# Binarised convolution and involution on raw semaphores: small-tensor zeroing and the selection matrices that build the span weights

A Trainium2 kernel in raw Bass, reviewed for correctness before it was run.

## The reference

~~~python
import numpy as np
import jax
import jax.numpy as jnp
def _softmax(x, axis=-1):
    return jax.nn.softmax(x, axis=axis)
def _gelu(x):
    return jax.nn.gelu(x, approximate=True)
def _silu(x):
    return jax.nn.silu(x)
def _sigmoid(x):
    return jax.nn.sigmoid(x)
def _layernorm(x, axis=-1, eps=1e-05):
    m = jnp.mean(x, axis=axis, keepdims=True)
    v = jnp.var(x, axis=axis, keepdims=True)
    return (x - m) / jnp.sqrt(v + eps)
def _scatter_add(tgt, idx, src, axis=0):
    return tgt.at[idx].add(src)
def _segment_sum(src, seg, n):
    return jax.ops.segment_sum(src, seg, n)
kernel_name = 'mk_conv_preact_d2_conv_nchw256_r4_8675ad'
def setup_inputs(seed: int=0):
    np.random.seed(seed)
    _w = jnp.asarray
    def _rec_inputs():
        import jax
        import jax.numpy as jnp
        _gk = jax.random.key(seed)
        x = -0.0002091 + 1 * jax.random.normal(jax.random.fold_in(_gk, 1), (32, 64, 56, 56), jnp.float32)
        return x
    x = _rec_inputs()
    def _L0_conv_setup():
        import jax, jax.numpy as jnp
        import numpy as np
        OUT_CH = 64
        IN_CH = 64
        K = 3
        STRIDE = 1
        PAD = 1
        key = jax.random.key(seed)
        k_x, k_w, k_s = jax.random.split(key, 3)
        x = jax.random.normal(k_x, (32, IN_CH, 56, 56), dtype=jnp.float32)
        weight = jax.random.normal(k_w, (OUT_CH, IN_CH, K, K), dtype=jnp.float32) * 0.05
        scale = jnp.full((OUT_CH,), 0.001, dtype=jnp.float32)
        return {'x': x, 'weight': weight, 'scale': scale}
    _L0_conv_all = _L0_conv_setup()
    _L0_conv_in = {k: v for k, v in _L0_conv_all.items() if k in ('weight', 'scale')}
    del _L0_conv_all
    def _L1_conv_setup():
        import jax, jax.numpy as jnp
        import numpy as np
        K = 7
        G = 16
        P = K // 2
        EPS = 1e-05
        def _weight_norm(v, g):
            return v * (g / jnp.linalg.norm(v, axis=1))[:, None]
        key = jax.random.key(seed)
        ks = jax.random.split(key, 4)
        B, C, H, W = (8, 64, 16, 16)
        CR = C // 4
        KKG = K * K * G
        return {'x': jax.random.normal(ks[0], (B, C, H, W), jnp.float32), 'v_reduce': jax.random.normal(ks[1], (CR, C), jnp.float32) * 0.05, 'g_reduce': jnp.ones((CR,), jnp.float32), 'b_reduce': jnp.zeros((CR,), jnp.float32), 'bn_gamma': jnp.ones((CR,), jnp.float32), 'bn_beta': jnp.zeros((CR,), jnp.float32), 'bn_mean': jnp.zeros((CR,), jnp.float32), 'bn_var': jnp.ones((CR,), jnp.float32), 'v_span': jax.random.normal(ks[2], (KKG, CR), jnp.float32) * 0.05, 'g_span': jnp.ones((KKG,), jnp.float32), 'b_span': jnp.zeros((KKG,), jnp.float32)}
    _L1_conv_all = _L1_conv_setup()
    _L1_conv_in = {k: v for k, v in _L1_conv_all.items() if k in ('v_reduce', 'g_reduce', 'b_reduce', 'bn_gamma', 'bn_beta', 'bn_mean', 'bn_var', 'v_span', 'g_span', 'b_span')}
    del _L1_conv_all
    return {'x': x, 'L0_conv_weight': _L0_conv_in['weight'], 'L0_conv_scale': _L0_conv_in['scale'], 'L1_conv_v_reduce': _L1_conv_in['v_reduce'], 'L1_conv_g_reduce': _L1_conv_in['g_reduce'], 'L1_conv_b_reduce': _L1_conv_in['b_reduce'], 'L1_conv_bn_gamma': _L1_conv_in['bn_gamma'], 'L1_conv_bn_beta': _L1_conv_in['bn_beta'], 'L1_conv_bn_mean': _L1_conv_in['bn_mean'], 'L1_conv_bn_var': _L1_conv_in['bn_var'], 'L1_conv_v_span': _L1_conv_in['v_span'], 'L1_conv_g_span': _L1_conv_in['g_span'], 'L1_conv_b_span': _L1_conv_in['b_span']}
def reference(x, L0_conv_weight, L0_conv_scale, L1_conv_v_reduce, L1_conv_g_reduce, L1_conv_b_reduce, L1_conv_bn_gamma, L1_conv_bn_beta, L1_conv_bn_mean, L1_conv_bn_var, L1_conv_v_span, L1_conv_g_span, L1_conv_b_span):
    import jax
    import jax.numpy as jnp
    def _L0_conv_ref(x, weight, scale):
        import jax, jax.numpy as jnp
        import numpy as np
        OUT_CH = 64
        IN_CH = 64
        K = 3
        STRIDE = 1
        PAD = 1
        xb = jnp.sign(x)
        wb = jnp.sign(weight)
        y = jax.lax.conv_general_dilated(xb, wb, window_strides=(STRIDE, STRIDE), padding=[(PAD, PAD), (PAD, PAD)], rhs_dilation=(1, 1), dimension_numbers=('NCHW', 'OIHW', 'NCHW'))
        return y * scale[None, :, None, None]
    def _L1_conv_ref(x, v_reduce, g_reduce, b_reduce, bn_gamma, bn_beta, bn_mean, bn_var, v_span, g_span, b_span):
        import jax, jax.numpy as jnp
        import numpy as np
        K = 7
        G = 16
        P = K // 2
        EPS = 1e-05
        def _weight_norm(v, g):
            return v * (g / jnp.linalg.norm(v, axis=1))[:, None]
        B, C, H, W = x.shape
        D = C // G
        w_r = _weight_norm(v_reduce, g_reduce)
        r = jnp.einsum('oc,bchw->bohw', w_r, x) + b_reduce[:, None, None]
        scale = (bn_gamma / jnp.sqrt(bn_var + EPS))[:, None, None]
        r = jax.nn.relu((r - bn_mean[:, None, None]) * scale + bn_beta[:, None, None])
        w_s = _weight_norm(v_span, g_span)
        ker = jnp.einsum('oc,bchw->bohw', w_s, r) + b_span[:, None, None]
        ker = ker.reshape(B, K, K, G, H, W).transpose(0, 3, 1, 2, 4, 5)
        ker = ker.reshape(B, G, K * K, H, W)
        xp = jnp.pad(x, ((0, 0), (0, 0), (P, P), (P, P)))
        xp = xp.reshape(B, G, D, H + 2 * P, W + 2 * P)
        out = jnp.zeros((B, G, D, H, W), x.dtype)
        for ki in range(K):
            for kj in range(K):
                out = out + xp[:, :, :, ki:ki + H, kj:kj + W] * ker[:, :, ki * K + kj][:, :, None]
        return out.reshape(B, C, H, W)
    def _gn(v, G=32, eps=1e-05):
        B_, C_, H_, W_ = v.shape
        g = v.reshape(B_, G, C_ // G, H_, W_)
        m = jnp.mean(g, axis=(2, 3, 4), keepdims=True)
        s = jnp.var(g, axis=(2, 3, 4), keepdims=True)
        return ((g - m) / jnp.sqrt(s + eps)).reshape(v.shape)
    def _ln_c(v, eps=1e-06):
        m = jnp.mean(v, axis=1, keepdims=True)
        s = jnp.var(v, axis=1, keepdims=True)
        return (v - m) / jnp.sqrt(s + eps)
    def _ln_t(v, eps=1e-05):
        m = jnp.mean(v, axis=-1, keepdims=True)
        s = jnp.var(v, axis=-1, keepdims=True)
        return (v - m) / jnp.sqrt(s + eps)
    def _to_tokens(v):
        B_, C_, H_, W_ = v.shape
        return v.reshape(B_, C_, H_ * W_).transpose(0, 2, 1)
    def _from_tokens(t, like):
        B_, C_, H_, W_ = like.shape
        return t.transpose(0, 2, 1).reshape(B_, C_, H_, W_)
    x = x + _L0_conv_ref(_gn(x), L0_conv_weight, L0_conv_scale)
    x = x + _L1_conv_ref(_gn(x), L1_conv_v_reduce, L1_conv_g_reduce, L1_conv_b_reduce, L1_conv_bn_gamma, L1_conv_bn_beta, L1_conv_bn_mean, L1_conv_bn_var, L1_conv_v_span, L1_conv_g_span, L1_conv_b_span)
    return x
_drawn_inputs = setup_inputs
def setup_inputs(seed=0):
    import zlib
    import numpy as np
    out = dict(_drawn_inputs(seed))
    spreads = {'L0_conv_scale': (0.0010000000474974513, 0.2),
     'L1_conv_g_reduce': (1.0, 0.2),
     'L1_conv_b_reduce': (0.0, 0.1),
     'L1_conv_bn_gamma': (1.0, 0.2),
     'L1_conv_bn_beta': (0.0, 0.1),
     'L1_conv_bn_mean': (0.0, 0.1),
     'L1_conv_bn_var': (1.0, 0.2),
     'L1_conv_g_span': (1.0, 0.2),
     'L1_conv_b_span': (0.0, 0.1)}
    factors = {}
    for name, (base, spread) in spreads.items():
        noise = np.random.default_rng([zlib.crc32(name.encode()), seed]).standard_normal(out[name].shape)
        drawn = base * np.exp(spread * noise) if base else spread * noise
        out[name] = jnp.asarray(drawn.astype(out[name].dtype))
    for name, factor in factors.items():
        out[name] = (out[name] * factor).astype(out[name].dtype)
    return out
~~~

## The kernel before

This version failed with a data race:

~~~text
RaceCondition: Single-core race (core 0)
WRITE(small) without proper synchronization with prior op WRITE(small) which is Pool instruction #9, but this WRITE is only synchronized with Pool instructions through #4.
Prior Instruction I-2889 :  PL Memset out=[dt.uint32@small_set:[[64, 128], [1, 64]]] mode=Const constant=0  update:S[zeroed]++1
Current Instruction I-22749 : DVE TensorReduce wait:S[part_ready]>=4 out=[dt.float32@small_set:[[64, 128], [1, 1]]] in=[dt.float32@rowsums_set:[[56, 128], [1, 56]]] op=AluOpType.add axis=AxisListType.X  update:S[sum_ready]++1
~~~

~~~python
from contextlib import ExitStack
import concourse.bass as bass
from concourse import mybir
F32 = mybir.dt.float32
F16 = mybir.dt.float16
BF16 = mybir.dt.bfloat16
U32 = mybir.dt.uint32
ALU = mybir.AluOpType
ACT = mybir.ActivationFunctionType
AX = mybir.AxisListType
B, C, H, W = 32, 64, 56, 56
PAIRS = B // 2
HW = H * W
GROUPS, GC = 16, 4
O = 16
HALVES, OH = 2, 8
K, PAD = 7, 3
TAPS = K * K
PY, PX = 4, 2
POS = PY * PX
IY, IX = PY + K - 1, PX + K - 1
HI = IY * IX
LOW1 = 48
STACK_ROWS = (128, 112)
JY, JX = H // PY, 4
J = JY * JX
E = W // (PX * JX)
N = J * 8
GP = GROUPS // 2
ORDER = (0, 2, 4, 6, 1, 3, 5, 7)
UNITS = E * GP
CY, XW = 32, 64
COLS = 2 * XW
PART = 2 * CY * C
CR = 8
CHUNKS = H // CR
CW = CR * W
XS, WS = 256.0, 1024.0
EPS = 1e-5
TINY = 1e-30
C_ID, C_SEL = 0, 128
C_G = C_SEL + POS * 256
C_E = C_G + 128
C_R = C_E + 48
C_M = C_R + 256
C_N = C_M + 2
P_SCALE, P_G, P_B, P_GAMMA, P_BETA, P_MEAN, P_VAR, P_VT = range(8)
P_ROW = P_VT + O
P_CONV = P_ROW + C
P_N = P_CONV + 9 * C
FIRST_LOADS, LOADS, ZEROS = 16 * 3, 16 * 6, 5
XLOAD, STORE = 16 * 8, 16 * 8
PATCHLOAD = 16 * 15
DWRITE = 16 * 2
SPREAD = 16 * 16
STAT0_AT = 4
CONV_AT = {8: 0, 10: 1, 12: 2, 16: 3}
OUT1_AT = {17: 0, 18: 1}
STAT1_AT, STAT2_AT = 20, 22
T_AT = {26: 0, 28: 1, 32: 2, 33: 3}
RED_AT = {34: 0, 36: 1}
OUT0_AT = {42: 0, 44: 1}
ARRANGE1_AT, ARRANGE0_AT = 13, 41
SUMS_B, BIAS, SUMS_A = 3, (5, 6), 7
def turns(pairs):
    order = [("conv", 0, k) for k in range(4)] + [("sel", 0, k) for k in range(4)]
    order += [("t", 0, k) for k in range(4)] + [("red", 0, k) for k in range(2)]
    for p in range(pairs):
        for n in range(UNITS):
            order.append(("unit", p, n))
            if p + 1 < pairs and n in CONV_AT:
                order.append(("conv", p + 1, CONV_AT[n]))
            if p > 0 and n in OUT1_AT:
                order.append(("out", p - 1, 2 + OUT1_AT[n]))
            if p + 1 < pairs and n in T_AT:
                order.append(("t", p + 1, T_AT[n]))
            if p + 1 < pairs and n in RED_AT:
                order.append(("red", p + 1, RED_AT[n]))
            if n in OUT0_AT:
                order.append(("out", p, OUT0_AT[n]))
    return order + [("out", pairs - 1, 2), ("out", pairs - 1, 3)]
def build(nc, x, consts, params, span, gb_all, out, pairs=PAIRS):
    xv = x.rearrange("(p b) (g c) h w -> p b c g (h w)", b=2, c=GC)
    ov = out.rearrange("(p b) (g c) h w -> p b c g (h w)", b=2, c=GC)
    TURNS = turns(pairs)
    TURN = {t: i for i, t in enumerate(TURNS)}
    EALL = pairs * E
    with ExitStack() as ctx:
        def sb(name, shape, dt=F32):
            return ctx.enter_context(nc.sbuf_tensor(name, shape, dt))
        def sem(name):
            return ctx.enter_context(nc.semaphore(name))
        X = sb("patches", [128, 2, 2, J * 128], F16)
        wspan = sb("wspan", [128, 2, GROUPS, HALVES, 64], F16)
        wbias = sb("wbias", [128, 2, GROUPS, 32], F16)
        xs = sb("xs", [128, 3, HW])
        xn = sb("xn", [128, CY * COLS])
        parts = sb("parts", [128, 2, PART], F16)
        sgn = sb("sgn", [128, H + 2, W + 2], BF16)
        R = sb("relu", [128, 2, HALVES, 2 * HW // POS])
        rsum = sb("rsum", [128, PX, 2 * HW // POS])
        prod = sb("prod", [128, 2, HALVES, N])
        folded = sb("folded", [128, 8, N])
        osb = sb("osb", [128, N])
        U = sb("rows", [128, GROUPS, JY, 8])
        V = sb("blocks", [128, JY, GROUPS, 8])
        ident = sb("ident", [128, 128])
        gmat = sb("gmat", [128, 128])
        esum = sb("esum", [128, 48])
        back = sb("back", [128, 2, 128])
        convw = sb("convw", [128, 9, 128], BF16)
        wred = sb("wred", [128, 2, 32])
        mask = sb("mask", [128, 2])
        scale = sb("scale", [128, 1])
        red_scale = sb("red_scale", [128, 1])
        red_bias = sb("red_bias", [128, 1])
        alpha = sb("alpha", [128, 1])
        sm = sb("small", [128, 64])
        rowsums = sb("rowsums", [128, H])
        bn = sb("bn", [128, CHUNKS, 6])
        mv = sb("mv", [128, 2])
        Ybank = [ctx.enter_context(nc.psum_tensor(f"ybank{i}", [128, 2, 512], F32)) for i in range(3)]
        Obank = ctx.enter_context(nc.psum_tensor("obank", [128, 512], F32))
        Mbank = ctx.enter_context(nc.psum_tensor("mbank", [128, 512], F32))
        D = nc.dram_tensor("parts_dram", (2, 2, 128, PART), F16, kind="Internal").ap()
        G = nc.dram_tensor("sums_dram", (2, 128, N), F32, kind="Internal").ap()
        first_loaded = sem("first_loaded")
        setup_loaded = sem("setup_loaded")
        zeroed = sem("zeroed")
        setup_sqrt_in = sem("setup_sqrt_in")
        setup_sqrt_out = sem("setup_sqrt_out")
        convw_ready = sem("convw_ready")
        taps_ready = sem("taps_ready")
        sel_ready = sem("sel_ready")
        sel_read = sem("sel_read")
        bsel_ready = sem("bsel_ready")
        bsel_read = sem("bsel_read")
        chain = sem("chain")
        x_loaded = sem("x_loaded")
        stored = sem("stored")
        part_ready = sem("part_ready")
        sum_ready = sem("sum_ready")
        stat_ready = sem("stat_ready")
        stat_read = sem("stat_read")
        nmean_ready = sem("nmean_ready")
        sgn_ready = sem("sgn_ready")
        conv_ready = sem("conv_ready")
        conv_added = sem("conv_added")
        stats_ready = sem("stats_ready")
        var_ready = sem("var_ready")
        std_ready = sem("std_ready")
        affine_ready = sem("affine_ready")
        xn_ready = sem("xn_ready")
        t_ready = sem("t_ready")
        high_done = sem("high_done")
        low_done = sem("low_done")
        d_written = sem("d_written")
        patches_in = [sem("patches_in0"), sem("patches_in1")]
        r_ready = sem("r_ready")
        r_done = sem("r_done")
        r_spread = sem("r_spread")
        y_ready = sem("y_ready")
        prod_done = sem("prod_done")
        fold_done = sem("fold_done")
        osum_done = sem("osum_done")
        o_read = sem("o_read")
        sums_written = sem("sums_written")
        rows_in = sem("rows_in")
        arranged = sem("arranged")
        out_ready = sem("out_ready")
        out_added = sem("out_added")
        def bank(kind, p, k):
            return Ybank[TURN[kind, p, k] % 3]
        def read_by(kind, p, k):
            return {"unit": (prod_done, UNITS * p + k + 1), "conv": (conv_added, 4 * p + k + 1),
                    "sel": (sel_read, k + 1), "t": (low_done, 4 * p + k + 1), "red": (r_done, 2 * p + k + 1),
                    "out": (out_added, 4 * p + k + 1)}[kind]
        def image(p):
            return xs[:, p % 3, :].rearrange("p (h w) -> p h w", w=W)
        xn4 = xn[:].rearrange("p (cy x y) -> p cy x y", x=XW, y=2)
        Ev = parts[:].rearrange("m l (y h c) -> m l y h c", y=2, c=128)
        def by_chunk(k):
            return range(2 * k, min(2 * k + 2, CHUNKS))
        tmp = X[:].rearrange("p a b n -> p (a b n)").bitcast(F32)
        tmp16 = X[:].rearrange("p a b n -> p (a b n)")
        t_sel = tmp[0:TAPS, 0:POS * 256]
        t_span = tmp[0:TAPS, 2048:2048 + GROUPS * (O + 2)]
        t_gb = tmp[:, 2560:2560 + 2 * TAPS * GROUPS]
        t_par = tmp[:, 5376:5376 + P_N]
        t_sq = tmp[0:TAPS, 6272:6528]
        t_ss = tmp[0:TAPS, 6528:6544]
        t_rt = tmp[0:TAPS, 6560:6576]
        t_rs = tmp[0:TAPS, 6592:6608]
        t_u = tmp[0:TAPS, 6624:6640]
        t_w = tmp[0:TAPS, 6656:6912]
        t_b = tmp[0:TAPS, 6912:6928]
        t_row = tmp[:, 6944:6944 + C]
        t_sel16 = tmp16[0:TAPS, 16384:16384 + POS * 256].rearrange("t (p s n) -> t p s n", s=2, n=128)
        t_w16 = tmp16[0:TAPS, 18432:18432 + 512].rearrange("t (l n) -> t l n", l=2)
        t_b16 = tmp16[0:TAPS, 19200:19232].rearrange("t (l n) -> t l n", l=2)
        def col(i):
            return sm[:, i:i + 1]
        (S_SUM, S_NMEAN, S_GM, S_D, S_T, S_VE, S_SD, S_Y, S_U, S_RS, S_NB) = range(11)
        def cols(i, n):
            return sm[:, i:i + n]
        s_squares, s_roots, s_inverse, s_scratch = cols(20, 2), cols(22, 2), cols(24, 2), cols(26, 2)
        block = ctx.enter_context(nc.Block())
        @block.sync
        def _(sp):
            def load(p):
                for b in range(2):
                    for c in range(GC):
                        sp.dma_start(xs[4 * b + c:128:8, p % 3, :], xv[p][b][c]).then_inc(x_loaded, 16)
            def store(p):
                sp.wait_ge(out_added, 4 * (p + 1))
                for b in range(2):
                    for c in range(GC):
                        sp.dma_start(ov[p][b][c], xs[4 * b + c:128:8, p % 3, :]).then_inc(stored, 16)
            def parts_out(p):
                sp.wait_ge(low_done, 4 * (p + 1))
                if p > 0:
                    sp.wait_ge(d_written, DWRITE * p)
                for l in range(2):
                    sp.dma_start(D[p % 2, l], parts[:, l, :]).then_inc(d_written, 16)
            def patches(e):
                p, s = e // E, e % 2
                if e == 0:
                    sp.wait_ge(bsel_read, 2)
                    sp.wait_ge(sel_read, 4)
                    sp.wait_ge(convw_ready, 2)
                if e >= 2:
                    sp.wait_ge(y_ready, GP * (e - 1))
                    sp.wait_ge(patches_in[s], PATCHLOAD * (e // 2))
                sp.wait_ge(d_written, DWRITE * (p + 1))
                rows = [(0, a, 16 * a, 0) for a in range(5)] + [(1, a, HI + 16 * a, 0) for a in range(3)]
                rows += [(0, a, 16 * a, 1) for a in range(5)] + [(1, a, HI + 16 * (a - 3), 1) for a in range(3, 5)]
                for l, a, row, stack in rows:
                    first = ((p % 2) * 2 + l) * 128 * CY * 128 + 4 * JX * (e % E) * CY * 128
                    src = bass.AP(tensor=D.tensor, offset=first + (a % 2) * (CY // 2) * 128 + (a // 2) * 128,
                                  ap=[[CY * 128, 16], [4 * CY * 128, JX], [1, JY * 128]])
                    sp.dma_start(X[row:row + 16, s, stack, :], src).then_inc(patches_in[s], 16)
            def rows(e):
                p, eo = e // E, e % E % 4
                group = 2 * p + (e % E) // 4
                sp.wait_ge(sums_written, 16 * (e + 1))
                if group > 0:
                    sp.wait_ge(arranged, group)
                if e > 0:
                    sp.wait_ge(rows_in, 16 * e)
                src = bass.AP(tensor=G.tensor, offset=(e % 2) * 128 * N, ap=[[JY * 8, 32], [8 * N, 16], [1, JY * 8]])
                sp.dma_start(U[32 * eo:32 * eo + 32].rearrange("m g y n -> m g (y n)"), src).then_inc(rows_in, 16)
            sp.dma_start(gmat[:], consts[:, C_G:C_E]).then_inc(first_loaded, 16)
            sp.dma_start(t_par, params).then_inc(first_loaded, 16)
            sp.dma_start(mask[:], consts[:, C_M:C_N]).then_inc(first_loaded, 16)
            load(0)
            for dst, src in ((t_span, span), (t_gb, gb_all.broadcast_to((128, 2 * TAPS * GROUPS))),
                             (t_sel, consts[0:TAPS, C_SEL:C_G]), (ident[:], consts[:, C_ID:C_ID + 128]),
                             (esum[:], consts[:, C_E:C_R]),
                             (back[:].rearrange("p a b -> p (a b)"), consts[:, C_R:C_M])):
                sp.dma_start(dst, src).then_inc(setup_loaded, 16)
            sp.wait_ge(x_loaded, XLOAD)
            if pairs > 1:
                load(1)
            parts_out(0)
            patches(0)
            for p in range(pairs):
                for s in range(E):
                    e = E * p + s
                    if e + 1 < EALL:
                        patches(e + 1)
                    if s == 4 and p + 1 < pairs:
                        parts_out(p + 1)
                    if e > 0:
                        rows(e - 1)
                    if s == 2 and p > 0:
                        store(p - 1)
                    if s == 3 and p + 2 < pairs:
                        if p > 0:
                            sp.wait_ge(stored, STORE * p)
                        sp.wait_ge(x_loaded, XLOAD * (p + 2))
                        load(p + 2)
            rows(EALL - 1)
            store(pairs - 1)
            sp.wait_ge(stored, STORE * pairs)
        @block.gpsimd
        def _(pool):
            pool.memset(sgn[:].rearrange("p h w -> p (h w)").bitcast(U32), 0).then_inc(zeroed, 1)
            pool.memset(xn[:].bitcast(U32), 0).then_inc(zeroed, 1)
            pool.memset(wbias[:].rearrange("p a b c -> p (a b c)").bitcast(U32), 0).then_inc(zeroed, 1)
            pool.memset(wred[:].rearrange("p a b -> p (a b)").bitcast(U32), 0).then_inc(zeroed, 1)
            pool.memset(sm[:].bitcast(U32), 0).then_inc(zeroed, 1)
            for u in range(UNITS * pairs):
                pool.wait_ge(prod_done, u + 1)
                if u >= 8:
                    pool.wait_ge(osum_done, (u - 8) // 4 + 1)
                pool.tensor_tensor(folded[:, u % 8, :], prod[:, u % 2, 0, :], prod[:, u % 2, 1, :],
                                   ALU.add).then_inc(fold_done, 1)
        @block.scalar
        def _(act):
            act.wait_ge(first_loaded, FIRST_LOADS)
            for b in range(2):
                act.activation(convw[:].rearrange("p t (g b c) -> p t g b c", b=2, c=GC)[:, :, :, b, :],
                               t_par[:, P_CONV:P_N].rearrange("p (t g c) -> p t g c", t=9, c=GC),
                               ACT.Sign, scale=mask[:, b:b + 1]).then_inc(convw_ready, 1)
            def setup_roots():
                act.wait_ge(setup_sqrt_in, 1)
                act.activation(t_rt, t_ss, ACT.Sqrt).then_inc(setup_sqrt_out, 1)
                act.activation(s_roots, s_squares, ACT.Sqrt).then_inc(setup_sqrt_out, 1)
            def sign(p):
                act.wait_ge(nmean_ready, p + 1)
                if p > 0:
                    act.wait_ge(conv_ready, 4 * p)
                act.activation(sgn[:, 1:H + 1, 1:W + 1], image(p), ACT.Sign,
                               bias=col(S_NMEAN)).then_inc(sgn_ready, 1)
            def root(p):
                act.wait_ge(var_ready, p + 1)
                act.activation(col(S_SD), col(S_VE), ACT.Sqrt).then_inc(std_ready, 1)
            def normalize(p):
                act.wait_ge(affine_ready, p + 1)
                rows2 = image(p).rearrange("p (k y) w -> p k y w", y=2)
                for y in range(2):
                    act.activation(xn4[:, 1 + y:1 + y + H // 2, PAD:PAD + W, 1 - y], rows2[:, :, y, :], ACT.Identity,
                                   bias=col(S_NB), scale=col(S_RS)).then_inc(xn_ready, 1)
            def high(p, k):
                act.wait_ge(t_ready, 4 * p + k + 1)
                if p > 0:
                    act.wait_ge(d_written, DWRITE * p)
                act.activation(Ev[:, 0, :, 4 * k:4 * k + 4, :].rearrange("m y h c -> m y (h c)"),
                               bank("t", p, k)[:], ACT.Copy).then_inc(high_done, 1)
            def relu(p, k):
                act.wait_ge(r_ready, 2 * p + k + 1)
                if p > 0:
                    act.wait_ge(r_spread, SPREAD * p)
                act.activation(rsum[:, k, :].rearrange("m (n b) -> m b n", b=2),
                               bank("red", p, k)[:, :, 0:HW // POS],
                               ACT.Relu, bias=red_bias[:], scale=red_scale[:]).then_inc(r_done, 1)
            def spread(p):
                act.wait_ge(r_done, 2 * (p + 1))
                if p >= 2:
                    act.wait_ge(prod_done, UNITS * (p - 1))
                for t in range(2):
                    for dy in range(PY):
                        for h in range(HALVES):
                            act.dma_start(R[64 * t + 16 * dy:64 * t + 16 * dy + 16, p % 2, h, :],
                                          rsum[32 * dy + OH * h:32 * dy + OH * h + OH].rearrange("o x n -> o (x n)")
                                          ).then_inc(r_spread, 16)
            def gather(e):
                act.wait_ge(osum_done, 2 * (e + 1))
                if e > 0:
                    act.wait_ge(sums_written, 16 * e)
                act.activation(osb[:], Obank[:, 0:N], ACT.Copy, scale=alpha[:]).then_inc(o_read, 1)
                act.wait_ge(o_read, e + 1)
                if e >= 2:
                    act.wait_ge(rows_in, 16 * (e - 1))
                act.dma_start(G[e % 2], osb[:]).then_inc(sums_written, 16)
            def arrange(group):
                p, rows = group // 2, (128, 96)[group % 2]
                act.wait_ge(rows_in, 16 * (E * p + (4, 7)[group % 2]))
                if group > 0:
                    act.wait_ge(out_ready, 2 * group)
                act.activation(V[0:rows].rearrange("m y g n -> m g y n"), U[0:rows], ACT.Copy).then_inc(arranged, 1)
            act.wait_ge(zeroed, ZEROS)
            sign(0)
            setup_roots()
            root(0)
            normalize(0)
            for k in range(4):
                high(0, k)
            act.wait_ge(taps_ready, 1)
            for k in range(2):
                relu(0, k)
            spread(0)
            for p in range(pairs):
                more = p + 1 < pairs
                for n in range(UNITS):
                    if more and n in T_AT:
                        high(p + 1, T_AT[n])
                    if more and n in RED_AT:
                        relu(p + 1, RED_AT[n])
                    if n % GP == SUMS_B and E * p + n // GP > 0:
                        gather(E * p + n // GP - 1)
                    if more and n == STAT0_AT:
                        sign(p + 1)
                    if more and n == STAT2_AT:
                        root(p + 1)
                        normalize(p + 1)
                    if more and n == max(RED_AT):
                        spread(p + 1)
                    if p > 0 and n == ARRANGE1_AT:
                        arrange(2 * p - 1)
                    if n == ARRANGE0_AT:
                        arrange(2 * p)
            gather(EALL - 1)
            arrange(2 * pairs - 1)
        @block.tensor
        def _(pe):
            def turn(kind, p, k):
                i = TURN[kind, p, k]
                if i >= 3:
                    pe.wait_ge(*read_by(*TURNS[i - 3]))
            def stat(p, n):
                if n == 0:
                    pe.wait_ge(sum_ready, p + 1)
                    rhs = col(S_SUM)
                else:
                    pe.wait_ge(stats_ready, 2 * p + n)
                    rhs = mv[:, 0:1] if n == 1 else col(S_T)
                if 3 * p + n > 0:
                    pe.wait_ge(stat_read, 3 * p + n)
                pe.matmul(Mbank[:, 0:1], gmat[:], rhs, start=True, stop=True).then_inc(stat_ready, 1)
            def conv(p, k):
                turn("conv", p, k)
                if k == 0:
                    pe.wait_ge(sgn_ready, p + 1)
                for i, row in enumerate(by_chunk(k)):
                    for tap in range(9):
                        dh, dw = tap // 3, tap % 3
                        mm = pe.matmul(bank("conv", p, k)[:, i, 0:CW], convw[:, tap, :],
                                       sgn[:, CR * row + dh:CR * row + dh + CR, dw:dw + W],
                                       start=(tap == 0), stop=(tap == 8))
                mm.then_inc(conv_ready, 1)
            def select(k):
                turn("sel", 0, k)
                for i in range(2):
                    at, sel = bank("sel", 0, k), t_sel16[:, 2 * k + i]
                    pe.matmul(at[:, i, 0:256], sel[:, 0, :], t_w16[:, 0, :], start=True, stop=True)
                    pe.matmul(at[:, i, 256:512], sel[:, 1, :], t_w16[:, 0, :], start=True, stop=False)
                    mm = pe.matmul(at[0:HI, i, 256:512], sel[:, 0, 0:HI], t_w16[:, 1, :], start=False, stop=True)
                mm.then_inc(sel_ready, 1)
            def select_bias():
                for pos in range(POS):
                    sel, n = t_sel16[:, pos], 32 * pos
                    pe.matmul(Obank[:, n:n + 16], sel[:, 0, :], t_b16[:, 0, :], start=True, stop=True)
                    pe.matmul(Obank[:, n + 16:n + 32], sel[:, 1, :], t_b16[:, 0, :], start=True, stop=False)
                    mm = pe.matmul(Obank[0:HI, n + 16:n + 32], sel[:, 0, 0:HI], t_b16[:, 1, :], start=False, stop=True)
                mm.then_inc(bsel_ready, 1)
            def transposes(p, k):
                turn("t", p, k)
                if k == 0:
                    pe.wait_ge(xn_ready, 2 * (p + 1))
                for y in range(2):
                    for h in range(4):
                        cy = 2 * (4 * k + h) + y
                        mm = pe.transpose(bank("t", p, k)[:, y, 128 * h:128 * h + 128],
                                          xn[:, COLS * cy:COLS * cy + COLS], ident[:])
                mm.then_inc(t_ready, 1)
            def reduce(p, k):
                turn("red", p, k)
                for b in range(2):
                    for dy in range(PY):
                        cy, yp = (dy + PAD) // 2, (dy + PAD) % 2
                        rhs = xn4[:, cy:cy + 2 * JY - 1:2, k + PAD:k + PAD + W - 1:2, yp].rearrange("p y x -> p x y")
                        mm = pe.matmul(bank("red", p, k)[32 * dy:32 * dy + 32, b, 0:HW // POS], wred[:, b, :], rhs,
                                       start=True, stop=True)
                mm.then_inc(r_ready, 1)
            def of_group(e, stack, g):
                return X[0:STACK_ROWS[stack], e % 2, stack, :].rearrange("k (j g n) -> k g j n", g=GROUPS, n=8)[:, g]
            def taps(p, n):
                turn("unit", p, n)
                e, gp = E * p + n // GP, ORDER[n % GP]
                if n % GP == 0:
                    pe.wait_ge(patches_in[e % 2], PATCHLOAD * (e // 2 + 1))
                for h in range(HALVES):
                    for stack in range(2):
                        for t in range(2):
                            g = 2 * gp + t
                            mm = pe.matmul(bank("unit", p, n)[64 * t:64 * t + 64, h, 0:N],
                                           wspan[0:STACK_ROWS[stack], stack, g, h, :], of_group(e, stack, g),
                                           start=(stack == 0), stop=(stack == 1))
                mm.then_inc(y_ready, 1)
            def bias(e, stack):
                if stack == 0 and e > 0:
                    pe.wait_ge(o_read, e)
                for i in range(4):
                    for t in range(4):
                        g = 4 * t + i
                        pe.matmul(Obank[32 * t:32 * t + 32, 0:N], wbias[0:STACK_ROWS[stack], stack, g, :],
                                  of_group(e, stack, g), start=(stack == 0 and i == 0), stop=False)
            def sums(e, half):
                pe.wait_ge(fold_done, GP * e + 4 * (half + 1))
                for i in range(4):
                    gp = ORDER[4 * half + i]
                    mm = pe.matmul(Obank[32 * (gp // 2):32 * (gp // 2) + 32, 0:N],
                                   esum[:, 16 - 16 * (gp % 2):48 - 16 * (gp % 2)], folded[:, 4 * half + i, :],
                                   start=False, stop=(half == 1))
                mm.then_inc(osum_done, 1)
            def outputs(p, k):
                turn("out", p, k)
                group, part = k // 2, k % 2
                rows, blocks = (128, 96)[group], (4, 3)[part]
                if part == 0:
                    pe.wait_ge(arranged, 2 * p + group + 1)
                for i in range(2):
                    for n in range(blocks):
                        by = 8 * part + blocks * i + n
                        mm = pe.transpose(bank("out", p, k)[:, i, rows * n:rows * (n + 1)],
                                          V[0:rows, by].rearrange("m g n -> m (g n)"), back[0:rows, group, 0:rows])
                mm.then_inc(out_ready, 1)
            pe.wait_ge(first_loaded, FIRST_LOADS)
            stat(0, 0)
            pe.wait_ge(convw_ready, 2)
            for k in range(4):
                conv(0, k)
            stat(0, 1)
            stat(0, 2)
            pe.wait_ge(taps_ready, 1)
            for k in range(4):
                select(k)
            select_bias()
            pe.wait_ge(setup_loaded, LOADS)
            for k in range(4):
                transposes(0, k)
            for k in range(2):
                reduce(0, k)
            pe.wait_ge(bsel_read, 2)
            for p in range(pairs):
                more = p + 1 < pairs
                for n in range(UNITS):
                    taps(p, n)
                    e, i = E * p + n // GP, n % GP
                    if i == SUMS_B and e > 0:
                        sums(e - 1, 1)
                    if i in BIAS:
                        bias(e, BIAS.index(i))
                    if i == SUMS_A:
                        sums(e, 0)
                    if more and n == STAT0_AT:
                        stat(p + 1, 0)
                    if more and n in CONV_AT:
                        conv(p + 1, CONV_AT[n])
                    if p > 0 and n in OUT1_AT:
                        outputs(p - 1, 2 + OUT1_AT[n])
                    if more and n == STAT1_AT:
                        stat(p + 1, 1)
                    if more and n == STAT2_AT:
                        stat(p + 1, 2)
                    if more and n in T_AT:
                        transposes(p + 1, T_AT[n])
                    if more and n in RED_AT:
                        reduce(p + 1, RED_AT[n])
                    if n in OUT0_AT:
                        outputs(p, OUT0_AT[n])
            sums(EALL - 1, 1)
            for k in (2, 3):
                outputs(pairs - 1, k)
        @block.vector
        def _(dve):
            links = [0]
            def link(ins):
                links[0] += 1
                ins.then_inc(chain, 1)
                dve.wait_ge(chain, links[0])
            def inv_root(y, v, root, u):
                link(dve.reciprocal(y, root))
                link(dve.tensor_tensor(u, y, y, ALU.mult))
                link(dve.tensor_tensor(u, u, v, ALU.mult))
                link(dve.tensor_scalar(u, u, -0.5, 1.5, ALU.mult, ALU.add))
                link(dve.tensor_tensor(y, y, u, ALU.mult))
            def split(high, low, src):
                link(dve.tensor_copy(high, src))
                link(dve.tensor_tensor(low, src, high, ALU.subtract))
            sv = t_span[:, 0:GROUPS * O]
            def squares():
                dve.wait_ge(first_loaded, FIRST_LOADS)
                dve.wait_ge(setup_loaded, LOADS)
                link(dve.tensor_copy(scale[:], t_par[:, P_SCALE:P_SCALE + 1]))
                link(dve.tensor_tensor(t_sq, sv, sv, ALU.mult))
                link(dve.tensor_reduce(t_ss, t_sq.rearrange("t (g o) -> t g o", o=O), AX.X, ALU.add))
                vrow = t_par[:, P_ROW:P_ROW + C]
                link(dve.tensor_tensor(t_row, vrow, vrow, ALU.mult))
                link(dve.tensor_reduce(s_squares[:, 0:1], t_row, AX.X, ALU.add))
                link(dve.tensor_scalar(s_squares[:, 1:2], t_par[:, P_VAR:P_VAR + 1], EPS, None, ALU.add))
                dve.tensor_copy(col(54), s_squares[:, 1:2]).then_inc(setup_sqrt_in, 1)
            def largest():
                link(dve.tensor_copy(t_sel16.rearrange("t p s n -> t (p s n)"), t_sel))
                link(dve.tensor_reduce(col(40), t_gb, AX.X, ALU.max, apply_absolute_value=True))
                link(dve.tensor_scalar(col(40), col(40), TINY, None, ALU.max))
                link(dve.reciprocal(col(41), col(40)))
                link(dve.tensor_scalar(alpha[:], col(40), 1.0 / (XS * WS), None, ALU.mult))
            def setup():
                dve.wait_ge(setup_sqrt_out, 2)
                inv_root(t_rs, t_ss, t_rt, t_u)
                inv_root(s_inverse, s_squares, s_roots, s_scratch)
                gs, bs = t_span[:, GROUPS * O:GROUPS * (O + 1)], t_span[:, GROUPS * (O + 1):GROUPS * (O + 2)]
                link(dve.tensor_scalar(t_u, gs, sm[0:TAPS, 41:42], WS, ALU.mult, ALU.mult))
                link(dve.tensor_tensor(t_u, t_u, t_rs, ALU.mult))
                link(dve.tensor_tensor(t_w.rearrange("t (g o) -> t g o", o=O), sv.rearrange("t (g o) -> t g o", o=O),
                                       t_u.unsqueeze(2).broadcast_to((TAPS, GROUPS, O)), ALU.mult))
                link(dve.tensor_scalar(t_b, bs, sm[0:TAPS, 41:42], WS, ALU.mult, ALU.mult))
                split(t_w16[:, 0, :], t_w16[:, 1, :], t_w)
                split(t_b16[:, 0, :], t_b16[:, 1, :], t_b)
                for b in range(2):
                    link(dve.tensor_scalar(wred[:, b, 0:O], t_par[:, P_VT:P_VT + O], mask[:, b:b + 1], None, ALU.mult))
                def par(i):
                    return t_par[:, i:i + 1]
                norm, deviation = s_inverse[:, 0:1], s_inverse[:, 1:2]
                u, v, w = col(50), col(51), col(52)
                link(dve.tensor_tensor(u, par(P_GAMMA), deviation, ALU.mult))
                link(dve.tensor_tensor(v, par(P_G), norm, ALU.mult))
                link(dve.tensor_tensor(v, v, u, ALU.mult))
                link(dve.tensor_scalar(red_scale[:], v, 1.0 / XS, None, ALU.mult))
                link(dve.tensor_tensor(w, par(P_B), par(P_MEAN), ALU.subtract))
                link(dve.tensor_tensor(w, w, u, ALU.mult))
                link(dve.tensor_tensor(red_bias[:], w, par(P_BETA), ALU.add))
                dve.tensor_copy(col(53), w).then_inc(taps_ready, 1)
                for k in range(4):
                    dve.wait_ge(sel_ready, k + 1)
                    dve.tensor_copy(
                        wspan[:, :, :, :, 16 * k:16 * k + 16].rearrange("k l g h (o x) -> k (l g h) o x", x=2),
                        bank("sel", 0, k)[:].rearrange("k x (n o) -> k n o x", o=OH)).then_inc(sel_read, 1)
                dve.wait_ge(bsel_ready, 1)
                for l in range(2):
                    at = wbias[:, l].rearrange("k (a r) n -> k a (r n)", r=4)
                    for r in range(4):
                        cp = dve.tensor_copy(
                            at[:, :, 40 * r:40 * r + 8],
                            Obank[:, 0:256].rearrange("k (p l a r) -> k l r a p", l=2, a=4, r=4)[:, l, r])
                    cp.then_inc(bsel_read, 1)
            def totals(p, k):
                if k == 0:
                    dve.wait_ge(x_loaded, XLOAD * (p + 1))
                dve.tensor_reduce(rowsums[:, H // 4 * k:H // 4 * (k + 1)], image(p)[:, H // 4 * k:H // 4 * (k + 1), :],
                                  AX.X, ALU.add).then_inc(part_ready, 1)
                if k == 3:
                    dve.wait_ge(part_ready, 4 * (p + 1))
                    dve.tensor_reduce(col(S_SUM), rowsums[:], AX.X, ALU.add).then_inc(sum_ready, 1)
            def negative_mean(p):
                dve.wait_ge(stat_ready, 3 * p + 1)
                dve.tensor_scalar(col(S_NMEAN), Mbank[:, 0:1], -1.0 / HW, None, ALU.mult).then_inc(stat_read, 1)
                dve.wait_ge(stat_read, 3 * p + 1)
                dve.tensor_copy(col(12), col(S_NMEAN)).then_inc(nmean_ready, 1)
            def chunks(p, k):
                rows = by_chunk(k)
                many = len(rows)
                at = xs[:, p % 3, CW * rows[0]:CW * (rows[-1] + 1)].rearrange("p (k n) -> p k n", k=many)
                dve.wait_ge(conv_ready, 4 * p + k + 1)
                dve.scalar_tensor_tensor(at, bank("conv", p, k)[:, 0:many, 0:CW], scale[:], at, ALU.mult,
                                         ALU.add).then_inc(conv_added, 1)
                dve.wait_ge(conv_added, 4 * p + k + 1)
                for i, row in enumerate(rows):
                    link(dve.bn_stats(bn[:, row, :], at[:, i, :]))
                if k == 3:
                    dve.bn_aggr(mv[:], bn[:].rearrange("p a b -> p (a b)")).then_inc(stats_ready, 1)
            def group_mean(p):
                dve.wait_ge(stat_ready, 3 * p + 2)
                dve.wait_ge(stats_ready, 2 * p + 1)
                link(dve.tensor_copy(col(S_GM), Mbank[:, 0:1]))
                link(dve.tensor_tensor(col(S_D), mv[:, 0:1], col(S_GM), ALU.subtract))
                link(dve.tensor_tensor(col(S_U), col(S_D), col(S_D), ALU.mult))
                dve.tensor_tensor(col(S_T), col(S_U), mv[:, 1:2], ALU.add).then_inc(stats_ready, 1)
                dve.wait_ge(stats_ready, 2 * (p + 1))
                dve.tensor_copy(col(13), col(S_T)).then_inc(stat_read, 1)
            def variance(p):
                dve.wait_ge(stat_ready, 3 * p + 3)
                link(dve.tensor_scalar(col(S_VE), Mbank[:, 0:1], EPS, None, ALU.add))
                dve.tensor_copy(col(15), col(S_VE)).then_inc(var_ready, 1)
            def affine(p):
                dve.wait_ge(std_ready, p + 1)
                inv_root(col(S_Y), col(S_VE), col(S_SD), col(S_U))
                link(dve.tensor_scalar(col(S_RS), col(S_Y), XS, None, ALU.mult))
                link(dve.tensor_tensor(col(16), col(S_GM), col(S_RS), ALU.mult))
                link(dve.tensor_scalar(col(S_NB), col(16), -1.0, None, ALU.mult))
                dve.tensor_copy(col(17), col(S_NB)).then_inc(affine_ready, 1)
                dve.tensor_copy(col(18), col(S_NB)).then_inc(stat_read, 1)
            def low(p, k):
                dve.wait_ge(high_done, 4 * p + k + 1)
                def at(l):
                    return Ev[:, l, :, 4 * k:4 * k + 4, :].rearrange("m y h c -> m y (h c)")
                dve.tensor_tensor(at(1), bank("t", p, k)[:], at(0), ALU.subtract).then_inc(low_done, 1)
            def product(p, n):
                u, e = UNITS * p + n, n // GP
                dve.wait_ge(y_ready, u + 1)
                if n == 0:
                    dve.wait_ge(r_spread, SPREAD * (p + 1))
                if u >= 2:
                    dve.wait_ge(fold_done, u - 1)
                dve.tensor_tensor(
                    prod[:, u % 2].rearrange("m h (n c) -> m h n c", c=GC),
                    bank("unit", p, n)[:, :, 0:N].rearrange("m h (n c) -> m h n c", c=GC),
                    R[:, p % 2, :, 2 * J * e:2 * J * (e + 1)].unsqueeze(3).broadcast_to((128, HALVES, 2 * J, GC)),
                    ALU.mult).then_inc(prod_done, 1)
            def added(p, k):
                group, part = k // 2, k % 2
                width, blocks = (32, 24)[group], (4, 3)[part]
                dve.wait_ge(out_ready, 4 * p + k + 1)
                rows = image(p)[:, 32 * part:32 * part + 8 * blocks, 32 * group:32 * group + width].rearrange(
                    "p (i r) x -> p i r x", i=2)
                dve.tensor_tensor(rows, bank("out", p, k)[:, :, 0:4 * blocks * width].rearrange(
                    "p i (r x) -> p i r x", x=width), rows, ALU.add).then_inc(out_added, 1)
            for k in range(4):
                totals(0, k)
            negative_mean(0)
            dve.wait_ge(zeroed, ZEROS)
            squares()
            largest()
            for k in range(4):
                chunks(0, k)
            group_mean(0)
            variance(0)
            affine(0)
            setup()
            for k in range(4):
                low(0, k)
            for p in range(pairs):
                more = p + 1 < pairs
                for n in range(UNITS):
                    product(p, n)
                    if more:
                        if n < 4:
                            totals(p + 1, n)
                        if n == STAT0_AT:
                            negative_mean(p + 1)
                        if n in CONV_AT:
                            chunks(p + 1, CONV_AT[n])
                    if p > 0 and n in OUT1_AT:
                        added(p - 1, 2 + OUT1_AT[n])
                    if more:
                        if n == STAT1_AT:
                            group_mean(p + 1)
                        if n == STAT2_AT:
                            variance(p + 1)
                        if n == STAT2_AT + 1:
                            affine(p + 1)
                        if n in T_AT:
                            low(p + 1, T_AT[n])
                    if n in OUT0_AT:
                        added(p, OUT0_AT[n])
            for k in (2, 3):
                added(pairs - 1, k)
def constants():
    import numpy as np
    c = np.zeros((128, C_N), np.float32)
    c[:, C_ID:C_ID + 128] = np.eye(128)
    for dy in range(PY):
        for dx in range(PX):
            pos = PX * dy + dx
            for stack in range(2):
                for row in range(128):
                    if row < HI:
                        a = row // 16 if stack == 0 else -1
                    else:
                        a = (row - HI) // 16 + 3 * stack
                    if not 0 <= a < 5:
                        continue
                    ky, kx = 2 * a + row % 2 - dy, row % 16 // 2 - dx
                    if 0 <= ky < K and 0 <= kx < K:
                        c[ky * K + kx, C_SEL + 256 * pos + 128 * stack + row] = 1
    for m in range(128):
        c[m, C_G + m // 2 * 2:C_G + m // 2 * 2 + 2] = 0.5
        c[m, C_E + 16 + 8 * (m // 64) + 2 * (m % 64 // 16) + m % 2] = 1
        c[m, C_M + m // 4 % 2] = 1
    for group, width in enumerate((32, 24)):
        for row in range(4 * width):
            eo, pos, jx = row // 32, row % 32 // 4, row % 4
            c[row, C_R + 128 * group + width * (pos // 2) + 8 * eo + 2 * jx + pos % 2] = 1
    return c
def layouts(w, scale, v_reduce, per_o, v_span, g_span, b_span):
    import numpy as np
    at = np.array([4 * (m // 8) + m % 4 for m in range(128)])
    p = np.zeros((128, P_N), np.float32)
    p[:, P_SCALE] = scale[at]
    for i, v in enumerate(per_o):
        p[:, P_G + i] = np.tile(v, 8)
    p[:, P_VT:P_VT + O] = v_reduce.T[at]
    p[:, P_ROW:P_CONV] = np.tile(v_reduce, (8, 1))
    p[:, P_CONV:P_N] = w.transpose(1, 2, 3, 0)[at].reshape(128, 9 * C)
    span = np.concatenate([v_span.reshape(TAPS, GROUPS * O), g_span.reshape(TAPS, GROUPS),
                           b_span.reshape(TAPS, GROUPS)], axis=1)
    gb = np.concatenate([g_span, b_span]).reshape(1, -1)
    return p, np.ascontiguousarray(span), gb
def inputs_of(x, L0_conv_weight, L0_conv_scale, L1_conv_v_reduce, L1_conv_g_reduce, L1_conv_b_reduce,
              L1_conv_bn_gamma, L1_conv_bn_beta, L1_conv_bn_mean, L1_conv_bn_var, L1_conv_v_span,
              L1_conv_g_span, L1_conv_b_span):
    import numpy as np
    per_o = [np.asarray(a) for a in (L1_conv_g_reduce, L1_conv_b_reduce, L1_conv_bn_gamma, L1_conv_bn_beta,
                                     L1_conv_bn_mean, L1_conv_bn_var)]
    p, span, gb = layouts(np.asarray(L0_conv_weight), np.asarray(L0_conv_scale), np.asarray(L1_conv_v_reduce),
                          per_o, np.asarray(L1_conv_v_span), np.asarray(L1_conv_g_span), np.asarray(L1_conv_b_span))
    return {"x_dram": np.ascontiguousarray(x), "consts_dram": constants(), "params_dram": p, "span_dram": span,
            "gb_dram": gb}
def kernel(**inputs):
    import concourse.bacc as bacc
    from concourse.bass_utils import run_bass_kernel_spmd
    arrays = inputs_of(**inputs)
    nc = bacc.Bacc("TRN2", target_bir_lowering=False, num_devices=1)
    ins = [nc.dram_tensor(n, a.shape, mybir.dt.from_np(a.dtype), kind="ExternalInput").ap() for n, a in arrays.items()]
    out = nc.dram_tensor("out_dram", (B, C, H, W), F32, kind="ExternalOutput").ap()
    build(nc, *ins, out)
    r = run_bass_kernel_spmd(nc, [arrays], core_ids=[0])
    return r.results[0]["out_dram"]
~~~

## The change

The kernel runs two pre-normalised layers over pairs of images: a sign-by-sign 3x3 convolution, then a 7x7 involution built from fp16 high/low patch products. Five engines are ordered by hand-written semaphores. This revision stops clearing `small`, since each of its columns is produced before it is used. It also gives the setup a third selection matrix per position, so that the low weight part accumulates over the same 128 partitions as the matmul that opens its group.

~~~diff
--- before.py
+++ after.py
@@ -38,18 +38,18 @@
 XS, WS = 256.0, 1024.0
 EPS = 1e-5
 TINY = 1e-30
 C_ID, C_SEL = 0, 128
-C_G = C_SEL + POS * 256
+C_G = C_SEL + POS * 384
 C_E = C_G + 128
 C_R = C_E + 48
 C_M = C_R + 256
 C_N = C_M + 2
 P_SCALE, P_G, P_B, P_GAMMA, P_BETA, P_MEAN, P_VAR, P_VT = range(8)
 P_ROW = P_VT + O
 P_CONV = P_ROW + C
 P_N = P_CONV + 9 * C
-FIRST_LOADS, LOADS, ZEROS = 16 * 3, 16 * 6, 5
+FIRST_LOADS, LOADS, ZEROS = 16 * 3, 16 * 6, 4
 XLOAD, STORE = 16 * 8, 16 * 8
 PATCHLOAD = 16 * 15
 DWRITE = 16 * 2
 SPREAD = 16 * 16
@@ -182,11 +182,11 @@
         def by_chunk(k):
             return range(2 * k, min(2 * k + 2, CHUNKS))
         tmp = X[:].rearrange("p a b n -> p (a b n)").bitcast(F32)
         tmp16 = X[:].rearrange("p a b n -> p (a b n)")
-        t_sel = tmp[0:TAPS, 0:POS * 256]
-        t_span = tmp[0:TAPS, 2048:2048 + GROUPS * (O + 2)]
-        t_gb = tmp[:, 2560:2560 + 2 * TAPS * GROUPS]
+        t_sel = tmp[0:TAPS, 0:POS * 384]
+        t_span = tmp[0:TAPS, 3072:3072 + GROUPS * (O + 2)]
+        t_gb = tmp[:, 3456:3456 + 2 * TAPS * GROUPS]
         t_par = tmp[:, 5376:5376 + P_N]
         t_sq = tmp[0:TAPS, 6272:6528]
         t_ss = tmp[0:TAPS, 6528:6544]
         t_rt = tmp[0:TAPS, 6560:6576]
@@ -194,11 +194,11 @@
         t_u = tmp[0:TAPS, 6624:6640]
         t_w = tmp[0:TAPS, 6656:6912]
         t_b = tmp[0:TAPS, 6912:6928]
         t_row = tmp[:, 6944:6944 + C]
-        t_sel16 = tmp16[0:TAPS, 16384:16384 + POS * 256].rearrange("t (p s n) -> t p s n", s=2, n=128)
-        t_w16 = tmp16[0:TAPS, 18432:18432 + 512].rearrange("t (l n) -> t l n", l=2)
-        t_b16 = tmp16[0:TAPS, 19200:19232].rearrange("t (l n) -> t l n", l=2)
+        t_sel16 = tmp16[0:TAPS, 16384:16384 + POS * 384].rearrange("t (p s n) -> t p s n", s=3, n=128)
+        t_w16 = tmp16[0:TAPS, 19456:19456 + 512].rearrange("t (l n) -> t l n", l=2)
+        t_b16 = tmp16[0:TAPS, 20032:20064].rearrange("t (l n) -> t l n", l=2)
         def col(i):
             return sm[:, i:i + 1]
         (S_SUM, S_NMEAN, S_GM, S_D, S_T, S_VE, S_SD, S_Y, S_U, S_RS, S_NB) = range(11)
         def cols(i, n):
@@ -287,9 +287,8 @@
             pool.memset(sgn[:].rearrange("p h w -> p (h w)").bitcast(U32), 0).then_inc(zeroed, 1)
             pool.memset(xn[:].bitcast(U32), 0).then_inc(zeroed, 1)
             pool.memset(wbias[:].rearrange("p a b c -> p (a b c)").bitcast(U32), 0).then_inc(zeroed, 1)
             pool.memset(wred[:].rearrange("p a b -> p (a b)").bitcast(U32), 0).then_inc(zeroed, 1)
-            pool.memset(sm[:].bitcast(U32), 0).then_inc(zeroed, 1)
             for u in range(UNITS * pairs):
                 pool.wait_ge(prod_done, u + 1)
                 if u >= 8:
                     pool.wait_ge(osum_done, (u - 8) // 4 + 1)
@@ -424,16 +423,16 @@
                 for i in range(2):
                     at, sel = bank("sel", 0, k), t_sel16[:, 2 * k + i]
                     pe.matmul(at[:, i, 0:256], sel[:, 0, :], t_w16[:, 0, :], start=True, stop=True)
                     pe.matmul(at[:, i, 256:512], sel[:, 1, :], t_w16[:, 0, :], start=True, stop=False)
-                    mm = pe.matmul(at[0:HI, i, 256:512], sel[:, 0, 0:HI], t_w16[:, 1, :], start=False, stop=True)
+                    mm = pe.matmul(at[:, i, 256:512], sel[:, 2, :], t_w16[:, 1, :], start=False, stop=True)
                 mm.then_inc(sel_ready, 1)
             def select_bias():
                 for pos in range(POS):
                     sel, n = t_sel16[:, pos], 32 * pos
                     pe.matmul(Obank[:, n:n + 16], sel[:, 0, :], t_b16[:, 0, :], start=True, stop=True)
                     pe.matmul(Obank[:, n + 16:n + 32], sel[:, 1, :], t_b16[:, 0, :], start=True, stop=False)
-                    mm = pe.matmul(Obank[0:HI, n + 16:n + 32], sel[:, 0, 0:HI], t_b16[:, 1, :], start=False, stop=True)
+                    mm = pe.matmul(Obank[:, n + 16:n + 32], sel[:, 2, :], t_b16[:, 1, :], start=False, stop=True)
                 mm.then_inc(bsel_ready, 1)
             def transposes(p, k):
                 turn("t", p, k)
                 if k == 0:
@@ -733,19 +732,19 @@
     c[:, C_ID:C_ID + 128] = np.eye(128)
     for dy in range(PY):
         for dx in range(PX):
             pos = PX * dy + dx
-            for stack in range(2):
+            for stack in range(3):
                 for row in range(128):
                     if row < HI:
-                        a = row // 16 if stack == 0 else -1
+                        a = row // 16 if stack != 1 else -1
                     else:
-                        a = (row - HI) // 16 + 3 * stack
+                        a = (row - HI) // 16 + 3 * stack if stack < 2 else -1
                     if not 0 <= a < 5:
                         continue
                     ky, kx = 2 * a + row % 2 - dy, row % 16 // 2 - dx
                     if 0 <= ky < K and 0 <= kx < K:
-                        c[ky * K + kx, C_SEL + 256 * pos + 128 * stack + row] = 1
+                        c[ky * K + kx, C_SEL + 384 * pos + 128 * stack + row] = 1
     for m in range(128):
         c[m, C_G + m // 2 * 2:C_G + m // 2 * 2 + 2] = 0.5
         c[m, C_E + 16 + 8 * (m // 64) + 2 * (m % 64 // 16) + m % 2] = 1
         c[m, C_M + m // 4 % 2] = 1
~~~

## The check

The check is the build for the chip, then a run in the instruction-level simulator with its race detector on. The run must end, and the outputs must be finite and agree with the reference within bounds. The ways it can end:

A. it passes
B. a data race: two accesses to the same memory (SBUF, PSUM or DRAM) that nothing orders, a PSUM bank conflict among them
C. a semaphore race: a wait that different increments can meet, or an increment or clear that is not ordered with a wait and can change what the wait sees
D. deadlock or hang: instructions wait on each other for ever, whether the build finds the cycle, the simulator stops, or the run times out
E. NaN or inf turns up in an output or on the way
F. wrong values: finite, but they differ from the reference by more than the check allows
G. a read of memory that was never written or still holds another tile's data, or an access out of bounds
H. the build refuses the kernel: no space, an operand or instruction that the hardware rules do not allow, or a check of the builder such as low-precision accumulation
I. the chip stops the program with an error

## The review, before the run

**Removed memset.** The reported race was Pool's clear of `sm` against the first `col(S_SUM)` write, which DVE issues before `dve.wait_ge(zeroed, ZEROS)`. That writer is gone. Pool now increments `zeroed` four times and `ZEROS` is 4, so both waits are met exactly.

Each `sm` column that is read has a full 128-partition writer first:
- Statistics columns 0 to 10 are produced within the pair.
- `s_squares` gets both columns before `setup_sqrt_in`, and ACT writes `s_roots`.
- Column 41 is written in `largest()` before `sm[0:TAPS, 41:42]` is read.

No NaN-filled column reaches an operand.

**New layout.** POS is 8, so `t_sel` is 3072 fp32 wide.
- fp32 ranges: span 3072–3360, `t_gb` 3456–5024, `t_par` 5376–6039, scratch 6272–7008.
- fp16 ranges: `t_sel16` 16384–19456, `t_w16` 19456–19968, `t_b16` 20032–20064, out of 28672.

Nothing overlaps. `C_G` moves to 3200, and the stride 384 agrees in the constants, the load and the `s=3` view.

**Selection values.** Matrix 0 puts high weights on all high rows and on the first 48 low rows. Matrix 1 fills rows 80–111 with taps a=3,4. Matrix 2 fills only rows 0–79. This gives hi·hi + lo·hi + hi·lo, as before.

**PSUM groups.** `start=True` on columns 256:512 clears written bits bank-wide, but columns 0:256 are already finished. The third matmul adds over the same 128 partitions. `taps` and `bias` open several groups in one bank, on disjoint 32-partition quadrants, which the Trainium skill's PSUM page calls independent. The Y tensors take six banks, and `Obank` and `Mbank` one each.

**X shared between setup and patches.** `patches(0)` waits for `bsel_read` 2, `sel_read` 4 and `convw_ready` 2. These cover DVE's, PE's and ACT's uses of the scratch. Later slots wait for `y_ready` GP*(e-1). The last `taps` of a strip follows both `bias` calls in PE order, so their reads are covered too.

**Y banks.** PE's order equals `turns()`, and every turn waits for the reader of turn i-3. `low_done` implies `high_done`.

**Other reuse.**
- `folded`: `(u - 8) // 4 + 1` names the sums call that read the slot.
- `prod`: waits for fold u-2.
- `R`: `prod_done` UNITS*(p-1).
- `xs`: load p+2 waits for store p-1.
- `D`: patches of pair p-1 have landed before `parts_out(p+1)`.
- `G`, `U`, `V`, `osb`: guarded by `rows_in`, `arranged`, `out_ready`, `sums_written`.
- `S_NMEAN`: rewritten after `conv_ready`, which implies that `sign` finished.
- `Mbank`: three `stat_read` increments per pair against waits of 3p+n.

**DMA counts.** 15 patch transfers give 240, 16 spreads give 256, and eight loads or stores give 128. Waits always ask for the complete set. This respects the skill's DMA page, where only the full count proves the data landed.

**Progress.** `parts_out(p+1)` blocks SP until n=33, but strip 5's patches are already queued. `rows(E*p+4)` needs the n=41 arrange, whose inputs are issued at s=4. The store at s=2 needs n=18, and strip 2 is loaded by then. No cycle found.

**Uninitialised reads.** X rows 112–127 of stack 1 are never read. `sgn`, `xn`, `wbias` and `wred` are cleared before partial writes.

**Numerics.** Normalised data scaled by 256 and weights bounded by 1024 fit fp16. `alpha` removes both factors. Variance adds the squared mean difference across the channel pair.

**Least trusted.** The previous run stopped at the first reductions, so everything later is unproven. The weakest spot is `outputs`, which passes the permutation `back` to `pe.transpose`. It is right if the operation is in.T @ matrix, as the skill's tensor-engine page states. The spread DMA, [8,1568] into [16,784], agrees in flat order.

Chances: A 66%, B 10%, C 3%, D 4%, E 2%, F 8%, G 3%, H 3%, I 1%.

Forecast: A

## The result

The version passed the check. It also gave the right result on a Trainium2 chip.

## Why

**The reported race.** The tool named Pool's memset of `small` and DVE's `TensorReduce` into one column of it. In `totals`, `dve.tensor_reduce(col(S_SUM), rowsums[:], AX.X, ALU.add)` runs for pair 0 before DVE reaches `dve.wait_ge(zeroed, ZEROS)`. The change deletes the memset, so no Pool instruction writes `sm` any more. The version then passed, and the earlier race text decides this point.

**Reads without the clear.** The simulator fills unwritten memory with NaN, so each `sm` column needs a writer before its first reader.
- `S_SUM` is written before `sum_ready`.
- `S_NMEAN` is written before `nmean_ready`.
- Both columns of `s_squares` are written through `link` before `setup_sqrt_in`, and ACT's root then fills `s_roots`.
- Column 41 comes from `link(dve.reciprocal(col(41), col(40)))` in `largest()`, before `setup()` reads it.

In the simulator, a read of a column without an earlier writer would have been a read of memory that was never written (not run).

**The count.** Pool now increments `zeroed` four times and `ZEROS` is 4. Had it stayed 5, ACT would have waited at `act.wait_ge(zeroed, ZEROS)`, ahead of `sign(0)`, for an increment that nothing issues, and the kernel would have hung (not run).

**Scratch inside `X`.** Eight positions of 384 give 3072 columns.
- In fp32 units, `t_sel` ends at 3072, `t_span` ends at 3360, `t_gb` runs 3456 to 5024, and `t_par` starts at 5376.
- In fp16 units, `t_sel16` runs 16384 to 19456, `t_w16` starts at 19456, and `t_b16` starts at 20032.

If `t_w16` had kept its old start of 18432, it would have begun 2048 elements into `t_sel16`, and its 512 elements would have overwritten parts of positions 5 and 6. DVE orders those writes itself, so the likely sign would have been wrong values rather than a race (not run).

**The stride.** `C_G = C_SEL + POS * 384`, the write to `c[ky * K + kx, C_SEL + 384 * pos + 128 * stack + row]` and the `s=3` view agree. A 256 left in the constants would have shifted the later matrices (not run).

**The third matrix.** `HI` is 80. Matrix 2 is non-zero only on rows 0 to 79, where it equals matrix 0. The third matmul therefore adds the low weights to the high rows and zero elsewhere. All three matmuls of a position cover 128 partitions, so the accumulating one names exactly the partitions that its `start=True` matmul opened. The opening matmul's clear covers the bank, but columns 0:256 are complete and nothing adds to them later.

**Release of the scratch.** `patches(0)` waits for `bsel_read` 2, `sel_read` 4 and `convw_ready` 2 before any patch overwrites `X`. The `bsel_read` wait is not the only guard for `select_bias`: SP first runs `parts_out(0)`, which waits for `low_done` 4, and that follows transposes that PE issues after `select_bias`. No run shows what the `bsel_read` wait adds by itself.

**What is not settled.** Two edits came together, and the earlier run stopped at the race. No run shows whether the old 80-partition matmul, `at[0:HI, i, 256:512]`, would have failed. Its sums are the same as the new form's, so the third matrix may have been needed or only tidier. The ordering of the later pairs rests on this one pass and the chip run, with no run that leaves any wait out.

## On a chip

The simulator's pass does not by itself show how a real core's PSUM bits behave: on trn2 they act per 32-partition quadrant and column and carry over from earlier kernels in the same process. By the code, each accumulation group opens with a `start=True` matmul over the partitions it later adds to, and the chip run gave the right result. Nothing shown covers repeated chip runs with other timing.

## The review in hindsight

The forecast of A was right. The deciding step was to treat the removed memset as two questions. The first was whether any Pool writer of `sm` remained and whether `ZEROS` matched the four increments. The second was whether each column had a writer before its reader, now that the clear was gone.

Working out the scratch ranges with numbers closed the other risk, because the old start of `t_w16` would have fallen inside the enlarged `t_sel16`. The three matrices were also checked by row range.

The review left one point untouched. It did not ask whether the old 80-partition accumulate was faulty, so it cannot say what the third matrix repairs. The runs do not answer that either. Its least trusted place, `outputs` with `back`, proved sound.

## What to carry to other kernels

When a race is cured by deleting an initialising write, check at least two things: that the semaphore target falls by the same count, and that every byte once cleared and still read has another writer ordered ahead of its first reader. When a table inside a shared scratch buffer grows, recompute every neighbour's range in its own element size, including views of another dtype. Check too that the host-side constants use the new stride.
